# A change to a kernel

A Trainium2 kernel in Tile for eight cores. Each change is traced through the code before it is run; then its result is given, and at the end why.

## The inputs

From the reference program:

~~~python
kernel_name = 'mk_adaln_d1_jaxref_r8_92bda3'
~~~

The reference program's inputs, by name, type and shape, before any split over the cores:

~~~text
L0_attn_x: bfloat16 [4, 1024, 128]
L0_attn_Wq: bfloat16 [128, 128]
L0_attn_Wk: bfloat16 [128, 128]
L0_attn_Wv: bfloat16 [128, 128]
L0_attn_Wo: bfloat16 [128, 128]
L0_ffn_rw1: bfloat16 [128, 128]
L0_ffn_rb1: bfloat16 [128]
L0_ffn_rw2: bfloat16 [128, 8]
L0_ffn_rb2: bfloat16 [8]
L0_ffn_we1: bfloat16 [8, 128, 512]
L0_ffn_be1: bfloat16 [8, 512]
L0_ffn_we2: bfloat16 [8, 512, 128]
L0_ffn_be2: bfloat16 [8, 128]
L0_c: bfloat16 [4, 128]
L0_wmod: bfloat16 [128, 768]
~~~

## The kernel

This version passes the check below. Lines that stand in the diff are not repeated here, as marked.

~~~python
import math
from collections import deque
from contextlib import ExitStack
import numpy as np
import concourse.bass as bass
from concourse import mybir
F32 = mybir.dt.float32
F32R = mybir.dt.float32r
BF = mybir.dt.bfloat16
AF = mybir.ActivationFunctionType
OP = mybir.AluOpType
AX = mybir.AxisListType
PSUM = bass.MemoryType.PSUM
ET = mybir.EngineType
D = 128
NT = 8
NQ = 4
NH = 16
HD = 8
NE = 8
EPS = 1e-5
ORDER = (0, 2, 1, 3)
LEAD = 5
def input_shard_spec():
    b = ("core_a", "core_b")
    return {"L0_attn_x": (b, None, None), "L0_c": (b, None)}
def _rope_table():
    pos = np.arange(1024, dtype=np.float32)
    fr = np.exp(np.arange(0, HD, 2, dtype=np.float32) * np.float32(-math.log(10000.0) / HD)).astype(np.float32)
    ang = (pos[:, None] * fr[None, :]).astype(np.float32)
    return np.concatenate([np.cos(ang), -np.sin(ang)], axis=1).astype(np.float32)
def _const_table():
    t = np.zeros((128, 132), np.float32)
    t[:, 0:128] = np.eye(128)
    r = np.arange(128) // 32
    t[:, 128] = (r % 2 == 0)
    t[:, 129] = (r % 2 == 1)
    t[:, 130] = EPS
    t[:, 131] = -0.5
    return t
def kernel(tc, ins, outs):
    nc = tc.nc
    out = outs[0]
# ... lines 44 to 53 stand in the diff
        pex = es.enter_context(tc.tile_pool(name="pex", bufs=3, space=PSUM))
        pmx = es.enter_context(tc.tile_pool(name="pmx", bufs=2, space=PSUM))
        pms = es.enter_context(tc.tile_pool(name="pms", bufs=1, space=PSUM))
        es.enter_context(tc.manual_schedule(engines={ET.PE, ET.DVE, ET.Activation, ET.Pool}))
        def ex1(shape=(128, 512), dt=F32):
            return pex.tile(list(shape), dt, tag="ex", name="ex")
        def mx2():
# ... lines 61 to 83 stand in the diff
        nc.sync.dma_start(out=rw1b[:], in_=ins["L0_ffn_rw1"][:, :])
        rw2b = cst.tile([128, 8], BF, name="rw2b")
        nc.sync.dma_start(out=rw2b[:], in_=ins["L0_ffn_rw2"][:, :])
        rb2b = cst.tile([1, 8], BF, name="rb2b")
# ... lines 88 to 109 stand in the diff
        nc.gpsimd.memset(ones[:], 1.0)
# ... lines 111 to 220 stand in the diff
        woT = cst.tile([128, 128], BF, name="woT")
        wos = cst.tile([128, 128], BF, name="wos")
        rb1h = cst.tile([128, 1], F32, name="rb1h")
        rw1 = cst.tile([128, 128], F32, name="rw1")
        rw2 = cst.tile([128, 8], F32, name="rw2")
        rb2 = cst.tile([1, 8], F32, name="rb2")
        dg = cst.tile([128, 3, 128], F32, name="dg")
        GB = cst.tile([128, 3, 128], F32, name="GB")
        w2s = cst.tile([128, NE, 4, 128], BF, name="w2s")
        be2s = cst.tile([1, NE, 128], BF, name="be2s")
# ... lines 231 to 250 stand in the diff
            nc.scalar.copy(woT[:], wop[:])
        def gb_rows():
            gp = ex1([128, 384])
            nc.tensor.matmul(gp[:], lhsT=ones[:], rhs=dg[:].rearrange("p a b -> p (a b)"), start=True, stop=True)
            nc.scalar.copy(GB[:].rearrange("p a b -> p (a b)"), gp[:])
        def w2_scale(e):
            nc.gpsimd.tensor_tensor(w2s[:, e], we2[:, e], GB[:, 0, :].unsqueeze(1).to_broadcast([128, 4, 128]), OP.mult)
            if e == NE - 1:
                nc.gpsimd.tensor_tensor(be2s[:], be2b[:], GB[0:1, 0, :].unsqueeze(1).to_broadcast([1, NE, 128]), OP.mult)
        ctx = cst.tile([128, NQ, NH, 8], BF, name="ctx")
        x1 = cst.tile([128, NQ, 128], F32, name="x1")
        h2T = cst.tile([128, 512], F32, name="h2T")
        h2b = cst.tile([128, 512], BF, name="h2b")
# ... lines 264 to 336 stand in the diff
            def mm(e_lo, e_hi):
                if e_lo == 0:
                    d["dn"] = pool([128, 4, 128])
                    dn = d["dn"]
                    nc.tensor.matmul(dn[:].rearrange("p e d -> p (e d)"), lhsT=onesb[:], rhs=be2s[:, 4 * e4:4 * e4 + 4, :].rearrange("p e d -> p (e d)"), start=True, stop=False, skip_group_check=True)
                dn = d["dn"]
                for ei in range(e_lo, e_hi):
                    for b in range(4):
                        nc.tensor.matmul(dn[:, ei, :], lhsT=hS[:, 4 * e4 + ei, b, hsl], rhs=w2s[:, 4 * e4 + ei, b, :], start=False, stop=(b == 3), skip_group_check=True)
            def comb():
                dn = d["dn"]
                for ei in range(4):
                    e = 4 * e4 + ei
                    dst = fin if e == NE - 1 else acc
                    nc.vector.scalar_tensor_tensor(dst[:, qt, :], dn[:, ei, :], wts[:, qt, e:e + 1], acc[:, qt, :], OP.mult, OP.add)
            r = [lambda a=a: mm(a, a + 4 // parts) for a in range(0, 4, 4 // parts)]
            r.append(comb)
# ... lines 354 to 366 stand in the diff
        def s_step():
            i = sst["blk"]
            if i >= 128:
                return
            sst["blk"] += 1
            h, hf = divmod(i, 2)
            u, j = heads[h]
            qt, g = divmod(u, 4)
            if hf == 0:
                sst["mx"] = mx2()
            mx = sst["mx"]
            r = slice(64 * (j // 2), 64 * (j // 2) + 64)
            Q = QE if j % 2 == 0 else QO
            nc.tensor.matmul(mx[:, hf, :], lhsT=Q[r, g, qt * 128:(qt + 1) * 128], rhs=KT[r, g, hf * 512:(hf + 1) * 512], start=True, stop=True)
            if hf == 1:
                nc.vector.tensor_reduce(mrow[:, h:h + 1], mx[:].rearrange("p a k -> p (a k)"), AX.X, OP.max)
                row = 32 * j + 24
                nc.sync.dma_start(out=Q[row:row + 1, g, qt * 128:(qt + 1) * 128], in_=mrow[:, h:h + 1])
        Ps = {}
# ... lines 386 to 404 stand in the diff
            if i0 % 8 == 0:
                cts[u] = ms1([128, 512])
            ct = cts[u][:, 0:36].rearrange("p (a b) -> p a b", a=4)
            keep_warm(cts[u][:, 64:512], i0 % 8 == 0)
            for i in range(i0, i0 + 4):
                h, hf = divmod(i, 2)
                j = heads[h][1]
                P = Ps.pop(i)
                for kt in range(4):
                    nc.tensor.matmul(ct[:, j, :], lhsT=P[:, kt, :], rhs=V[:, 4 * hf + kt, 4 * g + j, :], start=(i % 8 == 0 and kt == 0), stop=(hf == 1 and kt == 3), skip_group_check=True)
            if i0 % 8 == 4:
# ... lines 416 to 430 stand in the diff
            for e in range(NE):
                for b2 in range(2):
                    s_step()
                    ex = ex1([128, 2, 256])
                    for i in range(2):
                        b = 2 * b2 + i
                        nc.tensor.matmul(ex[:, i, :], lhsT=we1[:, e, b * 128:(b + 1) * 128], rhs=h2b[:, 0:256], start=True, stop=True)
# ... lines 438 to 456 stand in the diff
            s_step()
            t_step(i)
# ... lines 459 to 508 stand in the diff
~~~

## The check

Each version is built for the chip and then run in the instruction-level simulator with its race detector on. The run must end, and the outputs must be finite and agree with the reference within bounds. A version can fail by a data race, a semaphore race, a deadlock, NaN or inf, wrong values, a read of memory that it has not written, or a refusal by the build. The simulator fills memory that was never written with NaN and refuses most reads of bytes that still belong to an earlier tile. Tile gives a tile its slot at its first write; tiles of one tag take their slots in the order in which the code first writes them, while other ready work may be reordered; a deadlock over slots is found when the kernel is built. The race detector takes semaphore waits and drains, with what follows from them, as order. Queue order serves between TensorE's matmuls and transposes, except in the row-tile case below; on another engine it does not order a compute instruction's write after an earlier compute instruction's read, whatever the distance. It also counts as data races, when nothing orders them, two engines on one PSUM bank and 32-partition quadrant, reads included; two matmuls from different row tiles of one tiling mode into one bank and quadrant; and two Pool instructions in which different Q7 cores both read or both write the same 16 partitions, the cores being counted from each operand's start partition. A wait on an engine's compute instruction covers its earlier compute instructions. Most reads of SBUF or PSUM bytes last written under another tensor's name are refused, padding included.

## Change 1, to the kernel above

~~~diff
--- before.py
+++ after.py
@@ -44,10 +44,8 @@
     x, c = ins["L0_attn_x"], ins["L0_c"]
     table = nc.inline_tensor(_rope_table(), name="rope_table")
     const_d = nc.inline_tensor(_const_table(), name="const_table")
-    pid = nc.sync.partition_id()
-    half = pid % 2
-    own0 = half * 512
-    oth0 = (1 - half) * 512
+    own0 = (nc.sync.partition_id() % 2) * 512
+    own_t = (nc.vector.partition_id() % 2) * 4
     with ExitStack() as es:
         cst = es.enter_context(tc.sbuf_pool(name="cst", bufs=1))
         wrk = es.enter_context(tc.sbuf_pool(name="wrk", bufs=2))
@@ -61,23 +59,29 @@
             return pmx.tile([128, 2, 512], F32, tag="mx", name="mx")
         def ms1(shape, dt=F32):
             return pms.tile(list(shape), dt, tag="ms", name="ms")
+        def rows(t, n):
+            return t.rearrange("(t p) d -> p t d", p=128)
         xt = cst.tile([128, NT, 128], BF, name="xt")
-        nc.sync.dma_start(out=xt[:, 0:4, :], in_=x[0, bass.ds(own0, 512), :].rearrange("(t p) d -> p t d", p=128))
-        nc.sync.dma_start(out=xt[:, 4:8, :], in_=x[0, bass.ds(oth0, 512), :].rearrange("(t p) d -> p t d", p=128))
-        pack = cst.tile([34, 128], BF, name="pack")
-        nc.scalar.dma_start(out=pack[33:34, :], in_=c[:, :])
-        nc.scalar.dma_start(out=pack[0:32, :], in_=ins["L0_ffn_be1"][:, :].rearrange("e (b h) -> (e b) h", h=128))
-        nc.scalar.dma_start(out=pack[32:33, :], in_=ins["L0_ffn_rb1"][:].rearrange("(o d) -> o d", o=1))
+        wqkv = cst.tile([128, 3, 128], BF, name="wqkv")
+        cb = cst.tile([128, 1], BF, name="cb")
+        nc.scalar.dma_start(out=cb[:], in_=c[:, :].rearrange("o d -> d o"))
+        nc.sync.dma_start(out=xt[:, 0:4, :], in_=rows(x[0, 0:512, :], 4))
+        nc.sync.dma_start(out=xt[:, 4:8, :], in_=rows(x[0, 512:1024, :], 4))
         cf = cst.tile([128, 132], F32, name="cf")
         nc.gpsimd.dma_start(out=cf[:], in_=const_d[:, :])
         wmod = cst.tile([128, 768], BF, name="wmod")
         nc.gpsimd.dma_start(out=wmod[:], in_=ins["L0_wmod"][:, :])
-        wqkv = cst.tile([128, 3, 128], BF, name="wqkv")
-        for i, n in enumerate(("L0_attn_Wq", "L0_attn_Wk", "L0_attn_Wv")):
-            nc.scalar.dma_start(out=wqkv[:, i, :], in_=ins[n][:, :])
+        for i, n in enumerate(("L0_attn_Wk", "L0_attn_Wv", "L0_attn_Wq")):
+            nc.sync.dma_start(out=wqkv[:, i, :], in_=ins[n][:, :])
         tab = cst.tile([128, NT, 8], F32, name="tab")
-        nc.sync.dma_start(out=tab[:, 0:4, :], in_=table[bass.ds(own0, 512), :].rearrange("(t p) d -> p t d", p=128))
-        nc.sync.dma_start(out=tab[:, 4:8, :], in_=table[bass.ds(oth0, 512), :].rearrange("(t p) d -> p t d", p=128))
+        tabq = cst.tile([128, NQ, 8], F32, name="tabq")
+        nc.sync.dma_start(out=tab[:], in_=rows(table[:, :], 8))
+        nc.sync.dma_start(out=tabq[:], in_=rows(table[bass.ds(own0, 512), :], 4))
+        pack = cst.tile([128, 128], BF, name="pack")
+        nc.vector.memset(pack[:], 0.0)
+        xq = cst.tile([128, NQ, 128], BF, name="xq")
+        nc.sync.dma_start(out=pack[0:32, :], in_=ins["L0_ffn_be1"][:, :].rearrange("e (b h) -> (e b) h", h=128))
+        nc.sync.dma_start(out=pack[32:33, :], in_=ins["L0_ffn_rb1"][:].rearrange("(o d) -> o d", o=1))
         wo = cst.tile([128, 128], BF, name="wo")
         nc.sync.dma_start(out=wo[:], in_=ins["L0_attn_Wo"][:, :])
         rw1b = cst.tile([128, 128], BF, name="rw1b")
@@ -88,22 +92,23 @@
         nc.sync.dma_start(out=rb2b[:], in_=ins["L0_ffn_rb2"][:].rearrange("(o d) -> o d", o=1))
         be2b = cst.tile([1, NE, 128], BF, name="be2b")
         nc.sync.dma_start(out=be2b[:], in_=ins["L0_ffn_be2"][:, :].rearrange("(o e) d -> o e d", o=1))
+        nc.sync.dma_start(out=xq[:], in_=rows(x[0, bass.ds(own0, 512), :], 4))
         we1 = cst.tile([128, NE, 512], BF, name="we1")
         we2 = cst.tile([128, NE, 4, 128], BF, name="we2")
-        for e in range(NE):
-            nc.sync.dma_start(out=we2[:, e], in_=ins["L0_ffn_we2"][e].rearrange("(b p) d -> p b d", p=128))
+        for e in range(0, NE, 4):
+            nc.sync.dma_start(out=we2[:, e:e + 4], in_=ins["L0_ffn_we2"][e:e + 4].rearrange("e (b p) d -> p (e b) d", p=128).rearrange("p (e b) d -> p e b d", b=4))
         for e0 in (0, 4):
             nc.sync.dma_start(out=we1[:, e0:e0 + 4, :], in_=ins["L0_ffn_we1"][e0:e0 + 4].rearrange("e d h -> d e h"))
         idf, maskE, maskO, epsc, nhalf = cf[:, 0:128], cf[:, 128:129], cf[:, 129:130], cf[:, 130:131], cf[:, 131:132]
         V = cst.tile([128, NT, NH, 9], BF, name="V")
         KN = cst.tile([128, 4, NT, 4, 32], BF, name="KN")
         QN = cst.tile([128, 4, NQ, 4, 32], BF, name="QN")
-        warm = cst.tile([128, 1], F32, name="warm")
-        nc.vector.memset(warm[:], 0.0)
-        nc.scalar.activation(warm[:], warm[:], AF.Exp)
+        warm = cst.tile([128, 2], F32, name="warm")
+        nc.vector.memset(warm[:], 1.0)
+        nc.scalar.activation(warm[:, 0:1], warm[:, 1:2], AF.Exp)
         for g in range(4):
+            nc.vector.memset(KN[:, g, :, :, 24:32], 0.0)
             nc.vector.memset(KN[:, g, :, :, 24:25], -1.0)
-            nc.vector.memset(KN[:, g, :, :, 25:32], 0.0)
             nc.vector.memset(QN[:, g, :, :, 24:32], 0.0)
         nc.vector.memset(V[:, :, :, 8:9], 1.0)
         ones = cst.tile([128, 128], F32, name="ones")
@@ -111,110 +116,122 @@
         onesb = cst.tile([1, 128], BF, name="onesb")
         nc.gpsimd.memset(onesb[:], 1.0)
         idb = cst.tile([128, 128], BF, name="idb")
-        nc.scalar.copy(idb[:], idf)
-        pk = cst.tile([128, 34], F32, name="pk")
-        pkp = ms1([128, 34], BF)
-        nc.tensor.transpose(pkp[:], pack[:], idb[0:34, 0:34])
-        nc.vector.tensor_copy(pk[:], pkp[:])
-        ccol = pk[:, 33:34]
         sc = cst.tile([128, 2], F32, name="sc")
-        nc.scalar.activation(sc[:, 0:1], ccol, AF.Tanh, scale=0.5)
-        W = cst.tile([128, 256], F32R, name="W")
-        wps = ex1([128, 3, 128], BF)
-        for i in range(3):
-            nc.tensor.transpose(wps[:, i, :], wqkv[:, i, :], idb[:])
+        sch = cst.tile([128, 2], BF, name="sch")
+        nc.scalar.activation(sc[:, 0:1], cb[:], AF.Tanh, scale=0.5)
+        nc.scalar.activation(warm[:, 0:1], warm[:, 1:2], AF.Sqrt)
+        nc.vector.tensor_copy(idb[:], idf)
+        nc.vector.tensor_scalar(sc[:, 0:1], sc[:, 0:1], 1.0, 0.5, OP.add, OP.mult)
+        nc.vector.tensor_tensor(sc[:, 1:2], sc[:, 0:1], cb[:], OP.mult)
         st = cst.tile([128, NT, 6], F32, name="st")
         mv = cst.tile([128, NT, 2], F32, name="mv")
         rs = cst.tile([128, NT], F32, name="rs")
-        rt = cst.tile([128, NT], F32, name="rt")
         def stats(t4):
-            s4 = slice(4 * t4, 4 * t4 + 4)
             for t in range(4 * t4, 4 * t4 + 4):
                 nc.vector.bn_stats(st[:, t, :], xt[:, t, :])
             for t in range(4 * t4, 4 * t4 + 4):
                 nc.vector.bn_aggr(mv[:, t, :], st[:, t, :])
-            nc.gpsimd.tensor_scalar(rt[:, s4], mv[:, s4, 1], EPS, None, OP.add)
-            nc.gpsimd.tensor_tensor(rs[:, s4], rt[:, s4], nhalf.to_broadcast([128, 4]), OP.pow)
+            nc.scalar.activation(rs[:, 4 * t4:4 * t4 + 4], mv[:, 4 * t4:4 * t4 + 4, 1], AF.Sqrt, bias=epsc)
         stats(0)
-        nc.vector.tensor_scalar(sc[:, 0:1], sc[:, 0:1], 1.0, 0.5, OP.add, OP.mult)
-        nc.vector.tensor_tensor(sc[:, 1:2], sc[:, 0:1], ccol, OP.mult)
-        sch = cst.tile([128, 2], BF, name="sch")
         nc.vector.tensor_copy(sch[:, 0:1], sc[:, 1:2])
+        nc.vector.reciprocal(rs[:, 0:4], rs[:, 0:4])
         nc.vector.tensor_tensor(sch[:, 1:2], sc[:, 1:2], sch[:, 0:1], OP.subtract)
         mps = ms1([128, 6])
+        mod = cst.tile([128, 6], F32, name="mod")
+        sa, ca1, sb, cb1 = mod[:, 0:1], mod[:, 1:2], mod[:, 3:4], mod[:, 4:5]
+        W = cst.tile([128, 256], F32R, name="W")
+        hT = cst.tile([128, NT, 128], F32R, name="hT")
+        def make_xh(t):
+            xh = wrk.tile([128, 128], F32, tag="xh", name="xh", bufs=8)
+            nc.vector.tensor_scalar(xh[:], xt[:, t, :], mv[:, t, 0:1], rs[:, t:t + 1], OP.subtract, OP.mult)
+            return xh
+        def transpose_h(t4, xhs):
+            tp = ex1()
+            for t in range(4):
+                nc.tensor.transpose(tp[:, t * 128:(t + 1) * 128], xhs[t][:], idf)
+            nc.scalar.activation(hT[:, 4 * t4:4 * t4 + 4, :].rearrange("p a b -> p (a b)"), tp[:], AF.Identity, bias=sa, scale=ca1)
+        xh0 = [make_xh(t) for t in range(4)]
         for m in range(6):
             for k in range(2):
                 nc.tensor.matmul(mps[:, m:m + 1], lhsT=wmod[:, m * 128:(m + 1) * 128], rhs=sch[:, k:k + 1], start=(k == 0), stop=(k == 1))
-        mod = cst.tile([128, 6], F32, name="mod")
         nc.vector.tensor_copy(mod[:], mps[:])
-        nc.vector.tensor_scalar(mod[:, 1:2], mod[:, 1:2], 1.0, None, OP.add)
-        nc.vector.tensor_scalar(mod[:, 4:5], mod[:, 4:5], 1.0, None, OP.add)
-        sa, ca1, sb, cb1 = mod[:, 0:1], mod[:, 1:2], mod[:, 3:4], mod[:, 4:5]
-        nc.scalar.mul(W[:, 0:64], wps[:, 0, 0::2], 1.0 / math.sqrt(HD))
-        nc.scalar.copy(W[:, 64:128], wps[:, 1, 0::2])
-        nc.scalar.copy(W[:, 128:256], wps[:, 2, :])
-        hT = cst.tile([128, NT, 128], F32R, name="hT")
-        def make_h(t4):
-            tp = ex1()
-            for t in range(4 * t4, 4 * t4 + 4):
-                xh = wrk.tile([128, 128], F32, tag="xh", name="xh", bufs=8)
-                nc.vector.tensor_scalar(xh[:], xt[:, t, :], mv[:, t, 0:1], rs[:, t:t + 1], OP.subtract, OP.mult)
-                nc.tensor.transpose(tp[:, (t % 4) * 128:(t % 4 + 1) * 128], xh[:], idf)
-            nc.scalar.activation(hT[:, 4 * t4:4 * t4 + 4, :].rearrange("p a b -> p (a b)"), tp[:], AF.Identity, bias=sa, scale=ca1)
+        nc.vector.tensor_scalar(mod[:, 1:5:3], mod[:, 1:5:3], 1.0, None, OP.add)
+        transpose_h(0, xh0)
+        stats(1)
+        wps = ex1([128, 3, 128], BF)
+        for i in range(3):
+            nc.tensor.transpose(wps[:, i, :], wqkv[:, i, :], idb[:])
+        nc.scalar.copy(W[:, 0:64], wps[:, 0, 0::2])
+        nc.scalar.copy(W[:, 64:192], wps[:, 1, :])
+        nc.scalar.mul(W[:, 192:256], wps[:, 2, 0::2], 1.0 / math.sqrt(HD))
+        nc.vector.reciprocal(rs[:, 4:8], rs[:, 4:8])
+        xh1 = [make_xh(t) for t in range(4, 8)]
         kr = cst.tile([128, NT, NH, 8], F32, name="kr")
         qr = cst.tile([128, NQ, NH, 8], F32, name="qr")
-        def qkv(t4):
+        def kv(t4):
             pr = mx2()
             prv = pr[:].rearrange("p a (t c) -> p (a t) c", t=2)
             for i in range(4):
-                nc.tensor.matmul(prv[:, i, :], lhsT=hT[:, 4 * t4 + i, :], rhs=W[:], start=True, stop=True)
+                nc.tensor.matmul(prv[:, i, 0:192], lhsT=hT[:, 4 * t4 + i, :], rhs=W[:, 0:192], start=True, stop=True)
             return prv
-        def rope(prv, dst, c0, t4):
-            s4 = slice(4 * t4, 4 * t4 + 4)
-            src = prv[:, :, c0:c0 + 64].rearrange("p t (h i) -> p t h i", i=4)
-            for i, o in ((0, 0), (4, 4)):
-                cs = tab[:, s4, i:i + 4].unsqueeze(2).to_broadcast([128, 4, NH, 4])
-                nc.vector.tensor_tensor(dst[:, s4, :, o:o + 4], src, cs, OP.mult)
+        def rope(src, dst, tb, t0):
+            s4 = slice(t0, t0 + 4)
+            for o in (0, 4):
+                cs = tb[:, s4, o:o + 4].unsqueeze(2).to_broadcast([128, 4, NH, 4])
+                nc.vector.tensor_tensor(dst[:, s4, :, o:o + 4], src.rearrange("p t (h i) -> p t h i", i=4), cs, OP.mult)
         def vcopy(prv, t4):
-            nc.scalar.copy(V[:, 4 * t4:4 * t4 + 4, :, 0:8], prv[:, :, 128:256].rearrange("p t (h i) -> p t h i", i=8))
-        make_h(0)
-        stats(1)
-        p0 = qkv(0)
-        make_h(1)
-        rope(p0, kr, 64, 0)
-        rope(p0, qr, 0, 0)
-        p1 = qkv(1)
-        rope(p1, kr, 64, 1)
+            nc.scalar.copy(V[:, 4 * t4:4 * t4 + 4, :, 0:8], prv[:, :, 64:192].rearrange("p t (h i) -> p t h i", i=8))
+        p0 = kv(0)
+        transpose_h(1, xh1)
+        nc.scalar.activation(warm[:, 0:1], warm[:, 1:2], AF.Exp)
+        rope(p0[:, :, 0:64], kr, tab, 0)
+        hQ = cst.tile([128, NQ, 128], F32R, name="hQ")
+        nc.vector.tensor_copy(hQ[:], hT[:, bass.ds(own_t, 4), :])
+        p1 = kv(1)
+        pq = ex1([128, 4, 64])
+        for i in range(4):
+            nc.tensor.matmul(pq[:, i, :], lhsT=hQ[:, i, :], rhs=W[:, 192:256], start=True, stop=True)
+        rope(p1[:, :, 0:64], kr, tab, 4)
+        rope(pq[:], qr, tabq, 0)
         KT = cst.tile([128, 4, 1024], BF, name="KT")
         QE = cst.tile([128, 4, 512], BF, name="QE")
         QO = cst.tile([128, 4, 512], BF, name="QO")
         def split_a(g):
             hs = slice(4 * g, 4 * g + 4)
+            nc.scalar.copy(KN[:, g, :, :, 0:8], kr[:, :, hs, :])
             nc.scalar.copy(QN[:, g, :, :, 0:8], qr[:, :, hs, :])
-            nc.scalar.copy(KN[:, g, :, :, 0:8], kr[:, :, hs, :])
+            nc.gpsimd.tensor_copy(KN[:, g, :, :, 16:24], kr[:, :, hs, :])
             nc.gpsimd.tensor_copy(QN[:, g, :, :, 8:16], qr[:, :, hs, :])
-            nc.gpsimd.tensor_copy(KN[:, g, :, :, 16:24], kr[:, :, hs, :])
         def split_b(g, eng):
             hs = slice(4 * g, 4 * g + 4)
+            eng.tensor_tensor(KN[:, g, :, :, 8:16], kr[:, :, hs, :], KN[:, g, :, :, 0:8], OP.subtract)
             eng.tensor_tensor(QN[:, g, :, :, 16:24], qr[:, :, hs, :], QN[:, g, :, :, 0:8], OP.subtract)
-            eng.tensor_tensor(KN[:, g, :, :, 8:16], kr[:, :, hs, :], KN[:, g, :, :, 0:8], OP.subtract)
-        def trans_q(g, pool=ms1):
-            qp = pool([128, NQ, 128], BF)
+        def trans_q(g):
+            qp = ex1([128, NQ, 128], BF)
             for t in range(NQ):
                 nc.tensor.transpose(qp[:, t, :], QN[:, g, t].rearrange("p h r -> p (h r)"), idb[:])
             nc.scalar.mul(QE[:, g, :], qp[:].rearrange("p t k -> p (t k)"), maskE)
-            nc.scalar.mul(QO[:, g, :], qp[:].rearrange("p t k -> p (t k)"), maskO)
-        def trans_k(g, pool=ms1):
-            kp = pool([128, NT, 128], BF)
+            if g == 0:
+                nc.vector.tensor_scalar(QO[:, g, :], qp[:].rearrange("p t k -> p (t k)"), maskO, None, OP.mult)
+            else:
+                nc.scalar.mul(QO[:, g, :], qp[:].rearrange("p t k -> p (t k)"), maskO)
+        def trans_k(g):
+            kp = ex1([128, NT, 128], BF)
             for t in range(NT):
                 nc.tensor.transpose(kp[:, t, :], KN[:, g, t].rearrange("p h r -> p (h r)"), idb[:])
-            nc.scalar.copy(KT[:, g, :], kp[:].rearrange("p t k -> p (t k)"))
+            kv_ = kp[:].rearrange("p t k -> p (t k)")
+            if g == 0:
+                nc.vector.tensor_copy(KT[:, g, 0:512], kv_[:, 0:512])
+                nc.scalar.copy(KT[:, g, 512:1024], kv_[:, 512:1024])
+            else:
+                nc.scalar.copy(KT[:, g, :], kv_)
         split_a(0)
         split_b(0, nc.vector)
-        trans_q(0, ex1)
-        trans_k(0, ex1)
-        vcopy(p0, 0)
-        vcopy(p1, 1)
+        trans_k(0)
+        trans_q(0)
+        split_a(1)
+        split_b(1, nc.gpsimd)
+        pk = cst.tile([128, 33], F32, name="pk")
         gm = cst.tile([128, 6], F32, name="gm")
         ga, gb = gm[:, 0:1], gm[:, 1:2]
         gbcb, gbsb = gm[:, 4:5], gm[:, 5:6]
@@ -231,20 +248,25 @@
         be1T = pk[:, 0:32]
         rb1 = pk[:, 32:33]
         def gates():
-            for i, m in ((0, 2), (1, 5)):
-                nc.vector.tensor_scalar(gm[:, 2 + i:3 + i], mod[:, m:m + 1], 0.0, 2.0, OP.is_ge, OP.mult)
-                nc.vector.scalar_tensor_tensor(gm[:, i:i + 1], mod[:, m:m + 1], -1.0, mod[:, m:m + 1], OP.mult, OP.max)
-                nc.vector.tensor_scalar(gm[:, i:i + 1], gm[:, i:i + 1], 0.25, None, OP.max)
-                nc.vector.scalar_tensor_tensor(gm[:, i:i + 1], gm[:, 2 + i:3 + i], -1.0, gm[:, i:i + 1], OP.add, OP.mult)
+            g2, m2 = gm[:, 0:2], mod[:, 2:6:3]
+            nc.vector.tensor_scalar(gm[:, 2:4], m2, 0.0, 2.0, OP.is_ge, OP.mult)
+            nc.vector.scalar_tensor_tensor(g2, m2, -1.0, m2, OP.mult, OP.max)
+            nc.vector.tensor_scalar(g2, g2, 0.25, None, OP.max)
+            nc.vector.scalar_tensor_tensor(g2, gm[:, 2:4], -1.0, g2, OP.add, OP.mult)
             nc.gpsimd.tensor_tensor(gbcb, gb, cb1, OP.mult)
             nc.gpsimd.tensor_tensor(gbsb, gb, sb, OP.mult)
-            nc.gpsimd.tensor_scalar(rb1h[:], rb1, 0.5, None, OP.mult)
             nc.gpsimd.tensor_scalar(wos[:], wo[:], ga, None, OP.mult)
             for i, s in enumerate((gb, gbcb, gbsb)):
                 nc.gpsimd.tensor_scalar(dg[:, i, :], idf, s, None, OP.mult)
             nc.gpsimd.tensor_copy(rw1[:], rw1b[:])
             nc.gpsimd.tensor_scalar(rw2[:], rw2b[:], 0.5, None, OP.mult)
             nc.gpsimd.tensor_copy(rb2[:], rb2b[:])
+        def pk_t():
+            pkp = ex1([128, 33], BF)
+            nc.tensor.transpose(pkp[:], pack[0:33, :], idb[0:33, 0:33])
+            nc.scalar.copy(pk[:], pkp[:])
+            nc.gpsimd.tensor_scalar(rb1h[:], rb1, 0.5, None, OP.mult)
+            nc.gpsimd.memset(pack[32:33, :], 0.0)
         def wo_t():
             wop = ex1([128, 128], BF)
             nc.tensor.transpose(wop[:], wos[:], idb[:])
@@ -264,73 +286,89 @@
         wts = cst.tile([128, NQ, 8], F32, name="wts")
         acc = cst.tile([128, NQ, 128], F32, name="acc")
         fin = cst.tile([128, NQ, 128], BF, name="fin")
-        def post(qt):
+        def post(qt, tail=False):
             q0 = qt * 128
             d = {}
+            veng = nc.vector if tail else nc.scalar
+            def ps(dt=F32):
+                return mx2()[:].rearrange("p a k -> p (a k)")[:, 0:128] if tail else ex1([128, 128])[:]
+            def cp_(dst, src):
+                (nc.vector.tensor_copy if tail else nc.scalar.copy)(dst, src)
             def s1():
-                cp = ex1([128, 128], BF)
-                nc.tensor.transpose(cp[:], ctx[:, qt].rearrange("p h i -> p (h i)"), idb[:])
+                if tail:
+                    cp = pmx.tile([128, 2048], BF, tag="mx", name="mx")[:, 0:128]
+                else:
+                    cp = ex1([128, 128], BF)[:]
+                nc.tensor.transpose(cp, ctx[:, qt].rearrange("p h i -> p (h i)"), idb[:])
                 d["cT"] = wrk.tile([128, 128], BF, tag="cT", name="cT")
-                nc.scalar.copy(d["cT"][:], cp[:])
+                cp_(d["cT"][:], cp)
             def s2():
-                ap_ = ex1([128, 128])
-                nc.tensor.matmul(ap_[:], lhsT=idb[:], rhs=xt[:, qt, :], start=True, stop=False)
-                nc.tensor.matmul(ap_[:], lhsT=d["cT"][:], rhs=woT[:], start=False, stop=True)
-                nc.scalar.copy(x1[:, qt, :], ap_[:])
+                ap_ = ps()
+                nc.tensor.matmul(ap_, lhsT=idb[:], rhs=xq[:, qt, :], start=True, stop=False)
+                nc.tensor.matmul(ap_, lhsT=d["cT"][:], rhs=woT[:], start=False, stop=True)
+                d["x1"] = ap_
+                if not tail:
+                    nc.scalar.copy(x1[:, qt, :], ap_)
+                    d["x1"] = x1[:, qt, :]
             def s2b():
                 st2 = wrk.tile([128, 8], F32, tag="st2", name="st2")
-                nc.vector.bn_stats(st2[:, 0:6], x1[:, qt, :])
+                nc.vector.bn_stats(st2[:, 0:6], d["x1"])
                 nc.vector.bn_aggr(st2[:, 6:8], st2[:, 0:6])
                 r2 = wrk.tile([128, 2], F32, tag="r2", name="r2")
                 nc.gpsimd.tensor_scalar(r2[:, 0:1], st2[:, 7:8], EPS, None, OP.add)
                 nc.gpsimd.tensor_tensor(r2[:, 1:2], r2[:, 0:1], nhalf, OP.pow)
+                if tail:
+                    nc.vector.tensor_copy(x1[:, qt, :], d["x1"])
                 d["st2"], d["r2"] = st2, r2
             def s3a():
                 d["xh2"] = wrk.tile([128, 128], F32, tag="xh2", name="xh2")
                 nc.vector.tensor_scalar(d["xh2"][:], x1[:, qt, :], d["st2"][:, 6:7], d["r2"][:, 1:2], OP.subtract, OP.mult)
             def s3():
-                hp = ex1([128, 128])
-                nc.tensor.transpose(hp[:], d["xh2"][:], idf)
-                nc.scalar.activation(h2T[:, q0:q0 + 128], hp[:], AF.Identity, bias=sb, scale=cb1)
-                nc.gpsimd.tensor_copy(h2b[:, q0:q0 + 128], h2T[:, q0:q0 + 128])
+                hp = ps()
+                nc.tensor.transpose(hp, d["xh2"][:], idf)
+                if tail:
+                    nc.scalar.activation(h2b[:, q0:q0 + 128], hp, AF.Identity, bias=sb, scale=cb1)
+                    nc.vector.tensor_scalar(h2T[:, q0:q0 + 128], hp, cb1, sb, OP.mult, OP.add)
+                else:
+                    nc.scalar.activation(h2T[:, q0:q0 + 128], hp, AF.Identity, bias=sb, scale=cb1)
+                    nc.gpsimd.tensor_copy(h2b[:, q0:q0 + 128], h2T[:, q0:q0 + 128])
                 t1 = wrk.tile([128, 128], F32, tag="t1", name="t1")
                 nc.gpsimd.tensor_tensor(t1[:], d["xh2"][:], GB[:, 1, :], OP.mult)
                 nc.gpsimd.tensor_tensor(acc[:, qt, :], x1[:, qt, :], GB[:, 2, :], OP.add)
                 nc.gpsimd.tensor_tensor(acc[:, qt, :], acc[:, qt, :], t1[:], OP.add)
             def s4():
-                zp = ex1([128, 128])
-                nc.tensor.matmul(zp[:], lhsT=rw1[:], rhs=h2T[:, q0:q0 + 128], start=True, stop=True)
+                zp = ps()
+                nc.tensor.matmul(zp, lhsT=rw1[:], rhs=h2T[:, q0:q0 + 128], start=True, stop=True)
                 th = wrk.tile([128, 128], F32, tag="th", name="th")
-                nc.scalar.activation(th[:], zp[:], AF.Tanh, bias=rb1h[:], scale=0.5)
+                nc.scalar.activation(th[:], zp, AF.Tanh, bias=rb1h[:], scale=0.5)
                 zb = wrk.tile([128, 128], F32, tag="zb", name="zb")
-                nc.scalar.activation(zb[:], zp[:], AF.Identity, bias=rb1)
+                if tail:
+                    nc.vector.tensor_scalar(zb[:], zp, rb1, None, OP.add)
+                else:
+                    nc.scalar.activation(zb[:], zp, AF.Identity, bias=rb1)
                 d["th"], d["zb"] = th, zb
             def s5a():
                 d["sz"] = wrk.tile([128, 128], F32, tag="sz", name="sz")
                 nc.vector.scalar_tensor_tensor(d["sz"][:], d["th"][:], 1.0, d["zb"][:], OP.add, OP.mult)
             def s5():
-                lp = ex1([128, 8])
-                nc.tensor.matmul(lp[:], lhsT=d["sz"][:], rhs=rw2[:], start=True, stop=False)
-                nc.tensor.matmul(lp[:], lhsT=ones[0:1, :], rhs=rb2[:], start=False, stop=True)
+                lp = ps()[:, 0:8]
+                nc.tensor.matmul(lp, lhsT=d["sz"][:], rhs=rw2[:], start=True, stop=False)
+                nc.tensor.matmul(lp, lhsT=ones[0:1, :], rhs=rb2[:], start=False, stop=True)
                 d["lg"] = wrk.tile([128, 8], F32, tag="lg", name="lg")
-                nc.scalar.copy(d["lg"][:], lp[:])
+                cp_(d["lg"][:], lp)
             def s6():
                 lg = d["lg"]
-                tm = wrk.tile([128, 8], F32, tag="tm", name="tm")
-                nc.vector.max(tm[:], lg[:])
-                sh = wrk.tile([128, 8], F32, tag="sh", name="sh")
-                nc.vector.tensor_scalar(sh[:], lg[:], tm[:, 0:1], None, OP.subtract)
-                d["tm"], d["sh"] = tm, sh
+                tm = wrk.tile([128, 10], F32, tag="tm", name="tm")
+                nc.vector.max(tm[:, 0:8], lg[:])
+                nc.vector.tensor_scalar(tm[:, 8:9], tm[:, 0:1], tm[:, 1:2], -0.5, OP.add, OP.mult)
+                d["tm"] = tm
             def s6b():
                 d["ew"] = wrk.tile([128, 8], F32, tag="ew", name="ew")
-                nc.scalar.activation(d["ew"][:], d["sh"][:], AF.Exp)
+                nc.scalar.activation(d["ew"][:], d["lg"][:], AF.Tanh, bias=d["tm"][:, 8:9])
+                d["em"] = wrk.tile([128, 8], F32, tag="em", name="em")
+                nc.vector.tensor_scalar(d["em"][:], d["lg"][:], d["tm"][:, 1:2], 0.5, OP.is_ge, OP.mult)
             def s7():
-                em = wrk.tile([128, 8], F32, tag="em", name="em")
-                sm = wrk.tile([128, 1], F32, tag="sm", name="sm")
-                nc.vector.scalar_tensor_tensor(em[:], d["lg"][:], d["tm"][:, 1:2], d["ew"][:], OP.is_ge, OP.mult, accum_out=sm[:])
-                rsm = wrk.tile([128, 1], F32, tag="rsm", name="rsm")
-                nc.vector.reciprocal(rsm[:], sm[:])
-                nc.vector.tensor_scalar(wts[:, qt, :], em[:], rsm[:], None, OP.mult)
+                nc.vector.scalar_tensor_tensor(wts[:, qt, :], d["ew"][:], 1.0, d["em"][:], OP.add, OP.mult)
             return [s1, s2, s2b, s3a, s3, s4, s5a, s5, s6, s6b, s7]
         def down(hS, hsl, qt, e4, parts=1, pool=ex1):
             d = {}
@@ -354,13 +392,14 @@
             return r
         every = cst.tile([128, NQ, 8, 128], BF, name="every")
         ov = out[:, :, :].rearrange("b (r t p) d -> p t (b r) d", p=128, t=4)
-        def gather(q0, n, eng):
+        def gather(q0, n):
             for qt in range(q0, q0 + n):
                 with tc.collective(replica_groups=[list(range(8))], shared_outs=[every[:, qt]], sems=1) as cc:
                     (recv,) = cc.sems
                     cc.remote_dma_broadcast_einops(every[:, qt], fin[:, qt, :], remote_sem=recv, repeat="R p f -> S p R f")
                     cc.wait_inc(recv, 16, acquire=[every[:, qt]])
-                eng.dma_start(out=ov[:, qt], in_=every[:, qt])
+        def store(qt, eng):
+            eng.dma_start(out=ov[:, qt], in_=every[:, qt])
         heads = [(u, j) for u in range(16) for j in ORDER]
         mrow = cst.tile([128, 64], BF, name="mrow")
         sst = {"blk": 0, "mx": None}
@@ -386,19 +425,31 @@
         cts = {}
         def keep_warm(dst, start):
             nc.tensor.matmul(dst, lhsT=idb[:], rhs=KT[:, 0, 0:448], start=start, stop=True, skip_group_check=True)
-        def t_step(i):
-            h, hf = divmod(i, 2)
+        def t_mm(dst, h, hf, kt):
             u, j = heads[h]
             qt, g = divmod(u, 4)
             r = slice(64 * (j // 2), 64 * (j // 2) + 64)
             Q = QE if j % 2 == 0 else QO
+            k0 = (4 * hf + kt) * 128
+            nc.tensor.matmul(dst, lhsT=KT[r, g, k0:k0 + 128], rhs=Q[r, g, qt * 128:(qt + 1) * 128], start=True, stop=True)
+        def t_step(i):
+            h, hf = divmod(i, 2)
             ex = ex1([128, 4, 128])
             for kt in range(4):
-                k0 = (4 * hf + kt) * 128
-                nc.tensor.matmul(ex[:, kt, :], lhsT=KT[r, g, k0:k0 + 128], rhs=Q[r, g, qt * 128:(qt + 1) * 128], start=True, stop=True)
+                t_mm(ex[:, kt, :], h, hf, kt)
             P = wrk.tile([128, 4, 128], BF, tag="P", name="P", bufs=28)
             nc.scalar.activation(P[:].rearrange("p t q -> p (t q)"), ex[:].rearrange("p t q -> p (t q)"), AF.Exp)
-            Ps[i] = P
+            Ps[i] = P[:]
+        def t_pair(h, hf):
+            ex = mx2()
+            exv = ex[:].rearrange("p a (t q) -> p a t q", q=128)
+            for kt in range(4):
+                for a in range(2):
+                    t_mm(exv[:, a, kt, :], h + a, hf, kt)
+            P = wrk.tile([128, 2, 4, 128], BF, tag="P2", name="P2", bufs=6)
+            nc.scalar.activation(P[:].rearrange("p a t q -> p (a t q)"), ex[:].rearrange("p a t -> p (a t)"), AF.Exp)
+            for a in range(2):
+                Ps[2 * (h + a) + hf] = P[:, a]
         def pv(i0):
             u = i0 // 8
             qt, g = divmod(u, 4)
@@ -416,15 +467,17 @@
                 rl = wrk.tile([128, 4], F32, tag="rl", name="rl")
                 nc.vector.reciprocal(rl[:], ct[:, :, 8])
                 nc.vector.tensor_tensor(ctx[:, qt, 4 * g:4 * g + 4, :], ct[:, :, 0:8], rl[:].unsqueeze(2).to_broadcast([128, 4, 8]), OP.mult)
-        lead = {1: lambda: split_a(1), 2: lambda: split_b(1, nc.gpsimd), 3: lambda: trans_q(1), 4: lambda: trans_k(1),
-                5: lambda: split_a(2), 6: lambda: split_b(2, nc.gpsimd), 7: lambda: gates(), 8: lambda: trans_q(2), 9: lambda: trans_k(2)}
+        lead = {1: lambda: (vcopy(p0, 0), trans_k(1)), 3: lambda: (vcopy(p1, 1), trans_q(1)), 4: lambda: (split_a(2), split_b(2, nc.gpsimd)),
+                6: gates, 7: lambda: trans_k(2), 9: lambda: trans_q(2)}
         for k in range(2 * LEAD):
             s_step()
             if k in lead:
                 lead[k]()
         bg = deque()
-        fg = deque([lambda: split_a(3), lambda: split_b(3, nc.gpsimd), gb_rows, lambda: trans_q(3, ex1), lambda: trans_k(3, ex1), wo_t]
+        fg = deque([lambda: split_a(3), lambda: split_b(3, nc.gpsimd), gb_rows, pk_t, lambda: trans_k(3), lambda: trans_q(3), wo_t]
                    + [lambda e=e: w2_scale(e) for e in range(NE)])
+        def nop():
+            pass
         def moe2():
             hS = cst.tile([128, NE, 4, 256], BF, name="hS")
             q = deque()
@@ -438,19 +491,47 @@
                     for i in range(2):
                         b = 2 * b2 + i
                         nc.scalar.activation(hS[:, e, b, :], ex[:, i, :], AF.Silu, bias=be1T[:, 4 * e + b:4 * e + b + 1])
-                    for _ in range(1 if e < 7 else 2):
+                    for _ in range(2):
                         if q:
                             q.popleft()()
                 if e % 4 == 3:
                     for qt in range(2):
-                        q.extend(down(hS, slice(qt * 128, qt * 128 + 128), qt, e // 4, 4, ms1))
+                        q.extend(down(hS, slice(qt * 128, qt * 128 + 128), qt, e // 4, 4, ms1) + [nop, nop])
             return q
         NS = 128
         pvd = 6
         next_pv = 0
         moe_done = False
         dq = None
-        for i in range(NS):
+        late = False
+        i = 0
+        def run_bg(n=1):
+            for _ in range(n):
+                if bg:
+                    st_ = bg.popleft()
+                    if st_:
+                        st_()
+        def run_pv():
+            nonlocal next_pv
+            pv(next_pv)
+            next_pv += 4
+            if next_pv % 32 == 0 and next_pv < NS:
+                bg.extend([None] + post(next_pv // 32 - 1))
+        while i < NS:
+            if sst["blk"] >= 128 and i % 4 == 0 and not dq:
+                if not late:
+                    late = True
+                    store(0, nc.sync)
+                    store(1, nc.sync)
+                for hf in range(2):
+                    t_pair(i // 2, hf)
+                    if hf == 0 and next_pv <= i - 4:
+                        run_pv()
+                    else:
+                        keep_warm(cts[(next_pv - 1) // 8][:, 64:512], False)
+                    run_bg()
+                i += 4
+                continue
             if not moe_done and next_pv >= 72 and next_pv % 8 == 0 and not bg:
                 moe_done = True
                 dq = moe2()
@@ -459,50 +540,62 @@
             if dq:
                 dq.popleft()()
                 if not dq:
-                    gather(0, 2, nc.sync)
+                    gather(0, 2)
             elif i - pvd >= next_pv + 3:
-                pv(next_pv)
-                next_pv += 4
-                if next_pv % 32 == 0:
-                    if next_pv < NS:
-                        bg.extend([None] + post(next_pv // 32 - 1))
+                run_pv()
             elif fg and i < 32:
                 fg.popleft()()
-            elif bg and i % 2 == 0:
-                st_ = bg.popleft()
-                if st_:
-                    st_()
-        while next_pv < NS:
-            pv(next_pv)
-            next_pv += 4
-        tail = post(3)
-        def moe1(qt, stages):
-            hS = cst.tile([128, NE, 4, 128], BF, name="hS%d" % qt)
+            elif i % 2 == 0:
+                run_bg()
+            i += 1
+        while bg:
+            run_bg()
+        hS1 = {qt: cst.tile([128, NE, 4, 128], BF, name="hS%d" % qt) for qt in (2, 3)}
+        def up(qt, e):
+            ex = ex1()
             q0 = qt * 128
-            for e2 in range(4):
-                up = mx2()
-                for i in range(2):
-                    e = 2 * e2 + i
-                    nc.tensor.matmul(up[:, i, :], lhsT=pack[0:32, :], rhs=idb[0:32, 4 * e:4 * e + 4].unsqueeze(2).to_broadcast([32, 4, 128]), start=True, stop=False, skip_group_check=True)
-                    for b in range(4):
-                        nc.tensor.matmul(up[:, i, b * 128:(b + 1) * 128], lhsT=we1[:, e, b * 128:(b + 1) * 128], rhs=h2b[:, q0:q0 + 128], start=False, stop=(b == 3), skip_group_check=True)
-                nc.scalar.activation(hS[:, 2 * e2:2 * e2 + 2].rearrange("p e b t -> p (e b t)"), up[:].rearrange("p a t -> p (a t)"), AF.Silu)
-                if stages:
-                    stages.popleft()()
-                    if stages:
-                        stages.popleft()()
-            for e4 in range(2):
-                for s in down(hS, slice(0, 128), qt, e4):
-                    s()
-            while stages:
-                stages.popleft()()
-        while bg:
-            st_ = bg.popleft()
-            if st_:
-                st_()
-        for s in tail:
-            s()
-        moe1(2, deque())
-        gather(2, 1, nc.sync)
-        moe1(3, deque())
-        gather(3, 1, nc.sync)
+            nc.tensor.matmul(ex[:], lhsT=pack[:], rhs=idb[:, 4 * e:4 * e + 4].unsqueeze(2).to_broadcast([128, 4, 128]), start=True, stop=False, skip_group_check=True)
+            for b in range(4):
+                nc.tensor.matmul(ex[:, b * 128:(b + 1) * 128], lhsT=we1[:, e, b * 128:(b + 1) * 128], rhs=h2b[:, q0:q0 + 128], start=False, stop=(b == 3), skip_group_check=True)
+            nc.scalar.activation(hS1[qt][:, e].rearrange("p b t -> p (b t)"), ex[:], AF.Silu)
+        def dn1(qt, e4):
+            for f in down(hS1[qt], slice(0, 128), qt, e4, 1, ms1 if e4 == 0 else lambda sh: mx2()[:, 0, :].rearrange("p (e d) -> p e d", e=4)):
+                f()
+        while next_pv < NS - 4:
+            run_pv()
+        up(2, 0)
+        up(2, 1)
+        run_pv()
+        s1, s2, s2b, s3a, s3, s4, s5a, s5, s6, s6b, s7 = post(3, True)
+        s1()
+        up(2, 2)
+        s2()
+        s2b()
+        up(2, 3)
+        s3a()
+        up(2, 4)
+        s3()
+        up(2, 5)
+        s4()
+        up(2, 6)
+        s5a()
+        s5()
+        up(2, 7)
+        s6()
+        s6b()
+        dn1(2, 0)
+        s7()
+        up(3, 0)
+        up(3, 1)
+        up(3, 2)
+        dn1(2, 1)
+        gather(2, 1)
+        for e in range(3, 5):
+            up(3, e)
+        dn1(3, 0)
+        for e in range(5, 8):
+            up(3, e)
+        dn1(3, 1)
+        gather(3, 1)
+        store(2, nc.sync)
+        store(3, nc.scalar)
~~~

### Trace

1. Hunks in order.
- Top: `own0` on the sync queue; `own_t` (0 or 4) on VectorE.
- Loads: `xt` and `tab` in global order; new `cb`, `tabq`, `xq`; `pack` becomes [128,128]; `wqkv` becomes K, V, Q; `we2` in two DMAs.
- Prologue: `sch`, `rs` by Sqrt plus reciprocal, `xh` first, then `transpose_h`; `W` is Q-even at the end; `kv`, `hQ`, `pq`; `trans_q` and `trans_k` on tag ex.
- `gates` uses stepped columns; `pk_t` transposes 33 rows.
- `post(qt, tail)` uses tag mx in the tail; weights by tanh.
- `gather` and `store` are split.
- `t_mm`, `t_pair` (tag mx in PSUM, new SBUF tag `P2`, `bufs=6`).
- `lead` moves `vcopy`; `moe2` pops twice and adds two `nop`s per `down`.
- The main loop becomes `while` with a pair branch; the tail is rewritten with `up` and `dn1`.

2. Own rows. `hQ` copies `hT[:, bass.ds(own_t, 4), :]`, and `xq`, `tabq` use `own0` of the same parity, so queries, residual and rope agree. Keys and values in global order change only the order of a softmax sum. `W` columns: 0:64 K-even, 64:192 V, 192:256 Q-even. `kv` reads 0:192, `vcopy` takes 64:192, and `pq` uses 192:256. Consistent.

3. `pack`. It is zeroed whole, then rows 0:32 and 32 arrive by DMA. `pk_t` transposes 33 rows; the odd 2-byte count zeroes one half-word after column 32, by the Trainium skill's PSUM page, and `pk` reads only 0:33. In `up`, `lhsT=pack[:]` against `idb[:, 4 * e:4 * e + 4]` selects row 4e+b, and the other rows meet zeros of `idb`. Every one of the 128 rows has been written, so no NaN enters.

4. `trans_k(0)`: VectorE and ScalarE read halves of one bank of `kp`. Could they collide? Both reads go through one tile, and Tile orders two engines on a bank within a tensor. The same holds for `hp` in the tail of `s3`.

5. mx slots at the lead. `p0` and `p1` hold both slots; the matmul of `s_step` at k=0 needs `p0` freed, which needs `vcopy(p0, 0)`, emitted at k=1 on ScalarE. Last before it there come `split_a(0)`, `trans_k(0)`, `trans_q(0)` and `split_a(1)`, none dependent on that `s_step`. At k=2 the slot of `p1` waits on `vcopy(p1, 1)`; before that ScalarE has only the `trans_k(1)` copy, whose transposes precede k=2 on TensorE. No cycle there.

6. Row tiles in `t_pair`. h is even, so the pair is j=(0,2) or (1,3): rows 0:64 into bank a=0, rows 64:128 into bank a=1. Different row tiles go to different banks, so `exv[:, a, kt, :]` closes that.

7. `P2` has six slots. How far does `pv` lag when the pair branch starts? The loop must be run.
- Lead leaves `blk`=10. `pv(n)` runs when i-6 >= n+3, so at i=n+9: always odd, one trip in four.
- `fg` has 7+8=15 entries: nine at i=0..8, three at 10..12, three at 14..16. Finished before 32.
- `pv(28)` at i=37 makes next_pv 32: `bg` gets `[None]` plus 11 stages, 12 entries, popped on even i from 38 to 60.
- `pv(60)` at i=69 makes next_pv 64: another 12 entries, popped at 70, 72, ..., 92.
- `moe2` requires `next_pv >= 72 and next_pv % 8 == 0 and not bg`. At i=93 next_pv is 84, refused; `pv(84)` runs and gives 88. At i=94 `bg` is empty and 88 % 8 is 0, so `moe2` runs with next_pv=88.

8. Inside `moe2`: 8×2 calls of `s_step` take `blk` from 104 to 120. At e=3 `q` gains two `down` lists of four `mm`, one `comb` and two `nop`s: 14. For e=4..7 there are 16 pops, so these are used up. At e=7 another 14 are added and returned.
- i=94 to 107 pop one each from `dq`. That branch is ahead of the `pv` branch, so next_pv stays 88. `blk` reaches 128 at i=101, but the pair branch needs `not dq`, which fails at i=96, 100 and 104.
- Tag `P` then holds blocks 88..107, twenty tiles of 28. This fits.
- At i=108 `dq` is empty, `blk` is 128 and i % 4 is 0: the pair branch begins with a lag of 20.

9. Pair trips; each allocates two `P2` tiles and calls at most one `run_pv`, at hf=0.
- i=108: tiles 1, 2; `pv(88)`.
- i=112: tiles 3, 4; `pv(92)`, next_pv 96, `post(2)` enters `bg`.
- i=116: tiles 5, 6; `pv(96)`.
- i=120: tiles 7, 8; `pv(100)`.
- i=124: tiles 9, 10; `pv(104)`, next_pv 108.

Tile 1 holds `Ps[108]` and `Ps[110]`. Its readers are the matmuls of `pv(108)`, emitted only after the loop by `while next_pv < NS - 4: run_pv()`. Ten tiles are therefore written before the first of them is read, with six slots.

10. Does any order resolve this? Tile 7 is first written by the Exp of `t_pair(60, 0)` on ScalarE, which waits for the release of tile 1, hence for `pv(108)` on TensorE. TensorE is in the set given to `manual_schedule`, so it follows the code's order: it first has `t_pair(60, 1)` in the second mx slot, then `t_pair(62, 0)`, which needs the mx slot that the stuck Exp must read and free. So `t_pair(62, 0)` waits for the Exp, the Exp for `pv(108)`, and `pv(108)` stands behind `t_pair(62, 0)`. The cycle closes. ScalarE is ordered too, so the `post(2)` copies behind that Exp also stop. Only if TensorE could move `pv(104)` and `pv(108)` ahead would it open, which the manual order does not suggest.

11. Remaining places. In the tail, tag mx is used by `cp`, `ap_`, `hp`, `zp`, `lp` one after another, each freed by the following copy. `tm[:, 8:9]` is -(m1+m2)/2; tanh(lg+that) gives ±tanh((m1-m2)/2) for the top two, and 0.5(1+tanh) is the two-way softmax. `h2T` takes two F32 pointer scalars of one dtype. No fault was found there.

12. Weighing: the slot cycle over `P2` and mx follows from fixed counts and does not depend on timing. It should be met while the kernel is being built, before any simulated value or race. The forecast is a deadlock; the main doubt is whether the order on TensorE is as strict as `manual_schedule` indicates.

Verdict before the run: it deadlocks (chance of passing: 14 in 100).

### Result

The version deadlocked.

~~~text
concourse.bass_interp.DeadlockException: Deadlock detected!
Tile P2_2353 (needed by I-2354, InstActivation from kernel.py::450) is waiting for a slot of tag 'P2' (without tag= or offset=, a tile's tag is its name) of pool 'wrk' (bufs=6); all of that tag's slots are held by P2_2214, P2_2243, P2_2255, P2_2286, P2_2302, P2_2335.
Tile mx_2397 (needed by I-2398, InstMatmult from kernel.py::434) is waiting for a slot of tag 'mx' (without tag= or offset=, a tile's tag is its name) of pool 'pmx' (bufs=2); all of that tag's slots are held by mx_2344, mx_2377.
If the tiles on a line above must be live at the same time, raise bufs= for their tag or give some of them another tag.
Core 0, ins I-2387, InstActivation from kernel.py::450 deadlocked waiting for instruction I-2354, InstActivation from kernel.py::450 to start in instruction I-2387
Core 0, ins I-2391, InstActivation from kernel.py::333 deadlocked waiting for instruction I-2387, InstActivation from kernel.py::450 to start in instruction I-2391
Core 0, ins I-2392, InstTensorCopy from kernel.py::334 deadlocked waiting for instruction I-2391, InstActivation from kernel.py::333 to complete in instruction I-2392
Core 0, ins I-2394, InstTensorTensor from kernel.py::336 deadlocked waiting for instruction I-2392, InstTensorCopy from kernel.py::334 to start in instruction I-2394
Core 0, ins I-2395, InstTensorTensor from kernel.py::337 deadlocked waiting for instruction I-2394, InstTensorTensor from kernel.py::336 to start in instruction I-2395
Core 0, ins I-2396, InstTensorTensor from kernel.py::338 deadlocked waiting for instruction I-2394, InstTensorTensor from kernel.py::336 to complete in instruction I-2396
Core 0, ins I-2396, InstTensorTensor from kernel.py::338 deadlocked waiting for instruction I-2395, InstTensorTensor from kernel.py::337 to complete in instruction I-2396
[cut]
~~~

## Trying a fix

Steps 9 and 10 found it: `P2_2353` is tile 7, the six named holders are tiles 1 to 6, and `mx_2397` belongs to `t_pair(62, 0)`. Ten slots are needed. Separately, Pool's `memset(pack[32:33, :])` puts core 0 on core 2's partitions.

~~~diff
--- before.py
+++ after.py
@@ -267,5 +267,5 @@
             nc.scalar.copy(pk[:], pkp[:])
             nc.gpsimd.tensor_scalar(rb1h[:], rb1, 0.5, None, OP.mult)
-            nc.gpsimd.memset(pack[32:33, :], 0.0)
+            nc.vector.memset(pack[32:33, :], 0.0)
         def wo_t():
             wop = ex1([128, 128], BF)
@@ -447,5 +447,5 @@
                 for a in range(2):
                     t_mm(exv[:, a, kt, :], h + a, hf, kt)
-            P = wrk.tile([128, 2, 4, 128], BF, tag="P2", name="P2", bufs=6)
+            P = wrk.tile([128, 2, 4, 128], BF, tag="P2", name="P2", bufs=10)
             nc.scalar.activation(P[:].rearrange("p a t q -> p (a t q)"), ex[:].rearrange("p a t -> p (a t)"), AF.Exp)
             for a in range(2):
~~~

Five pair trips write ten `P2` tiles, so `bufs=10` removes every slot wait there. Four more slots cost 8 KiB per partition; the printed tiles add up to roughly 190 KiB before that, which should fit. The memset on VectorE waits only for the earlier transpose, so no cycle arises, and no Pool operand printed in the change then starts off partition 0. What may still show is a race or value fault in the new tail or prologue, never simulated so far. Chance of passing: 66 in 100.

The patched version passed the check.

The run confirms that ten `P2` slots and the memset on VectorE together pass the check; the patched version was not run on a chip. `bufs=10` cures the slot cycle and keeps all of the change, giving up 8 KiB per partition. No run showed a race at the Pool memset, so that part is unproven. The try's "Ten slots are needed" is too strict. Ten tiles are written before `pv(108)` is issued, but no TensorE work that the code puts before `pv(108)` needs the Exp of tile 10. By that order nine slots would already break the cycle; nine was not run. Letting `run_pv` run at both values of `hf` is another place to mend: by the same count `pv(108)` would then be issued at i=116, before tile 7.

## Why change 1 failed

The deciding rule comes from the message and the slot rule given with the check: a tile waits at its first write while every slot of its tag is held. If the release stands, on an engine kept in code order, behind work that needs the waiting tile, the build finds a deadlock. Before the change there was no pair branch and no tag `P2`; Exp tiles used tag `P` with `bufs=28`, which also absorbs the backlog left by `moe2`.

On a chip. The build stops while the instructions are being ordered, so no program exists and nothing reaches a chip.

The trace in hindsight. Steps 7 to 10 decided it, and recounted they hold.

Step 11 is false at "each freed by the following copy": in the tail `hp` and `zp` are each read by an `activation` and then a `tensor_scalar`, not a copy.

The doubt in step 12 over the strictness of `manual_schedule` rested on behaviour not printed; the result settles it for this case. Steps 2 to 6 closed their questions. Step 3 did not look at which engine zeroes row 32 of `pack`; the patched version moves that memset to VectorE.

To carry over. When a loop writes tiles that a consumer reads some trips later, count the tiles of the tag written before the last reader of the oldest one is issued, and compare that with `bufs`. Include the backlog at loop entry: it delays the first release even where the consumer keeps pace with the producer. A count above `bufs` only makes a wait. It is a deadlock where that reader stands, on an engine kept in code order, behind work that cannot go on until the waiting tile is written.
